# A change to a kernel

A Trainium2 kernel in raw Bass. Each change is traced through the code before it is run; then its result is given, and at the end why.

## The inputs

From the reference program:

~~~python
kernel_name = 'mk_conv_preact_d4_conv_nhwc128_r2_e324a9'
~~~

The reference program's inputs, by name, type and shape:

~~~text
x: float32 [1, 256, 256, 64]
L0_conv_mask: float32 [1, 256, 256]
L0_conv_norm_w: float32 [64]
L0_conv_norm_b: float32 [64]
L0_conv_w_left: float32 [64, 64]
L0_conv_w_right: float32 [64, 64]
L0_conv_w_lgate: float32 [64, 64]
L0_conv_w_rgate: float32 [64, 64]
L0_conv_w_ogate: float32 [64, 64]
L0_conv_onorm_w: float32 [64]
L0_conv_onorm_b: float32 [64]
L0_conv_w_out: float32 [64, 64]
L1_conv_norm_a: float32 [64]
L1_conv_norm_b: float32 [64]
L1_conv_Wl: float32 [64, 64]
L1_conv_bl: float32 [64]
L1_conv_Wr: float32 [64, 64]
L1_conv_br: float32 [64]
L1_conv_Wlg: float32 [64, 64]
L1_conv_blg: float32 [64]
L1_conv_Wrg: float32 [64, 64]
L1_conv_brg: float32 [64]
L1_conv_Wog: float32 [64, 64]
L1_conv_bog: float32 [64]
L1_conv_on_a: float32 [64]
L1_conv_on_b: float32 [64]
L1_conv_Wo: float32 [64, 64]
L1_conv_bo: float32 [64]
L2_conv_mask: float32 [1, 256, 256]
L2_conv_w_a_p: float32 [64, 64]
L2_conv_b_a_p: float32 [64]
L2_conv_w_a_g: float32 [64, 64]
L2_conv_b_a_g: float32 [64]
L2_conv_w_b_p: float32 [64, 64]
L2_conv_b_b_p: float32 [64]
L2_conv_w_b_g: float32 [64, 64]
L2_conv_b_b_g: float32 [64]
L2_conv_w_g: float32 [64, 64]
L2_conv_b_g: float32 [64]
L2_conv_w_z: float32 [64, 64]
L2_conv_b_z: float32 [64]
L2_conv_ln_in_scale: float32 [64]
L2_conv_ln_in_bias: float32 [64]
L2_conv_ln_out_scale: float32 [64]
L2_conv_ln_out_bias: float32 [64]
L3_conv_ln_in_g: float32 [64]
L3_conv_ln_in_b: float32 [64]
L3_conv_ln_out_g: float32 [64]
L3_conv_ln_out_b: float32 [64]
L3_conv_Wl: float32 [64, 64]
L3_conv_bl: float32 [64]
L3_conv_Wr: float32 [64, 64]
L3_conv_br: float32 [64]
L3_conv_Wo: float32 [64, 64]
L3_conv_bo: float32 [64]
L3_conv_Wlg: float32 [64, 64]
L3_conv_blg: float32 [64]
L3_conv_Wrg: float32 [64, 64]
L3_conv_brg: float32 [64]
L3_conv_Wog: float32 [64, 64]
L3_conv_bog: float32 [64]
~~~

## The kernel

This version passes the check below. Parts that the changes do not touch are left out, as marked.

~~~python
from contextlib import ExitStack
import concourse.bass as bass
from concourse import mybir
F32 = mybir.dt.float32
BF16 = mybir.dt.bfloat16
F16 = mybir.dt.float16
ALU = mybir.AluOpType
ACT = mybir.ActivationFunctionType
P = 128
N = 256
C = 64
HALF = 32
NT = N // P
BLK = 16
COLS = 2048
NCH = N * N // 2 // COLS
# ... lines 17 to 29 left out
K_CENTER, K_MEAN, K_GROUP, K_IDENT, K_DROP, K_LAST, K_SIDE, K_CENTER_OUT, K_END = \
# ... lines 31 to 36 left out
def pipeline(eng, rounds, per, *stages):
# ... lines 38 to 41 left out
    with eng.Fori(1, rounds) as i:
# ... lines 43 to 49 left out
def build(nc, x_in, masks, consts, params, out):
    ctx = ExitStack()
    with ctx:
# ... lines 53 to 55 left out
        def sem(name):
            s = Sem(ctx.enter_context(nc.semaphore(name)))
            sems.append(s)
            return s
        XT = nc.dram_tensor("XT", [NT, 8, P, COLS], F32).ap()
        XH = nc.dram_tensor("XH", [NT, 4, C, 8, 8, 256], F16).ap()
        XHA = nc.dram_tensor("XHA", [4, C, NT, N // 2, P], F16).ap()
        OS = nc.dram_tensor("OS", [NT, N // 16, P, 2, 256], F32).ap()
        LR = sb("LR", [P, NT, C, N])
        LRb = LR[:, :, :, :].rearrange("p t c m -> p (t c m)").bitcast(BF16)[:, 0:NT * C * N] \
            .rearrange("p (t c m) -> p t c m", t=NT, c=C)
        flat = LR[:, :, :, :].rearrange("p t c m -> p (t c m)")
        class Arena:
            def __init__(self, at=0):
                self.at = at
            def take(self, cols):
                v = flat[:, self.at:self.at + cols]
                self.at += cols
                assert self.at <= NT * C * N
                return v
        kept0 = sb("kept0", [P, HALF * N])
        obuf = [kept0[:, i * 16 * 256:(i + 1) * 16 * 256] for i in range(2)]
        first_home = sb("first_home", [P, COLS])[:, :]
        fourth_home = sb("fourth_home", [P, COLS], F16)
        squares_out = sb("squares_out", [P, COLS], BF16)
        xh_homes = [first_home, obuf[0][:, 0:COLS], obuf[0][:, COLS:2 * COLS]]
        xh_b = [[v[:, at:at + COLS // 2].bitcast(F16) for at in (0, COLS // 2)] for v in xh_homes]
        xh_b += [[fourth_home[:, :], squares_out[:, :].bitcast(F16)]]
        squares = [sb(f"squares{i}", [P, 4 * N]) for i in range(2)]
        rings = [[sb(f"{name}s", [P, 2 * BANK])[:, :], square[:, :]] for name, square in zip(("sig", "msg"), squares)]
        sig, msg = ([v[:, i * 256:(i + 1) * 256].rearrange("p (c m) -> p c m", c=C) for v in ring for i in range(4)]
                    for ring in rings)
        sum1 = sb("sum1", [P, NT, 2 * N])
        sum2 = sb("sum2", [P, NT, 2 * N])
        mask_sb = sb("mask_sb", [P, NT, N])
        kst = sb("kst", [P, K_END])
        prms = [sb(f"prm{i}", [P, W_END]) for i in range(2)]
        halves_of_w = [[sb(f"w{name}{i}", [P, 320], F16) for name in ("high", "low")] for i in range(2)]
        wogs = [[sb(f"wog{i}{part}", [P, P], F16) for part in range(2)] for i in range(2)]
        cen = sb("cen", [P, P])
        wout_cs = [sb(f"wout_c{i}", [P, P]) for i in range(2)]
        small = sb("small", [P, 16])
        stats = sb("stats", [P, 4 * NCH, 6])
        shift = small[:, 15:16]
        unscales = [small[:, i:i + 1] for i in (11, 13)]
        bias_cs = [small[:, i:i + 1] for i in (12, 14)]
        ones1 = sb("ones1", [1, P])
        ident_low = sb("ident_low", [P, P], BF16)
        eps1 = sb("eps1", [P, 1])
        epso = sb("epso", [P, 1])
        epsx = sb("epsx", [P, 1])
        banks = [ctx.enter_context(nc.psum_tensor(f"bank{i}", [P, GW], F32)) for i in range(4)]
        def bank(i):
            return banks[i // 2][:, (i % 2) * BANK:(i % 2 + 1) * BANK]
        loaded = [sem(f"loaded{i}") for i in range(3)]
        landed = [sem(f"landed{i}") for i in range(4)]
        loaded_xh = [sem(f"loaded_xh{i}") for i in range(4)]
        loaded_xt = [sem(f"loaded_xt{i}") for i in range(5)]
        stored = [sem(f"stored{i}") for i in range(4)]
# ... lines 115 to 120 stand in the diff
        late_folded = sem("late_folded")
        centered = sem("centered")
        variance = sem("variance")
        squared = sem("squared")
        logged = sem("logged")
        rooted = sem("rooted")
        normed = sem("normed")
        highs_ready = sem("highs_ready")
        lows_ready = sem("lows_ready")
        projected = sem("projected")
        gates_ready = sem("gates_ready")
        gates_masked = sem("gates_masked")
        gate_masked_v = sem("gate_masked_v")
        products_ready = sem("products_ready")
        contracted = sem("contracted")
        copied = sem("copied")
        copied_v = sem("copied_v")
        channel_sums = sem("channel_sums")
        sums_taken = sem("sums_taken")
        squares_ready = sem("squares_ready")
        summed = sem("summed")
        sums_cleared = sem("sums_cleared")
        turned = sem("turned")
        gate_projected = sem("gate_projected")
        out_projected = sem("out_projected")
        turned_back = sem("turned_back")
        scaled = sem("scaled")
        gate_ready = sem("gate_ready")
        tokens_ready = sem("tokens_ready")
        mean_off = sem("mean_off")
        gated_ready = sem("gated_ready")
        x_ready = sem("x_ready")
        stats_taken = sem("stats_taken")
        summed_up = sem("summed_up")
        moment = sem("moment")
        normalized = sem("normalized")
        weights = sem("weights")
        folded = sem("folded")
        tick = sem("tick")
        def advance(*counts):
            for sem_, n in counts:
                sem_.n += n
        K = lambda c, rows=P: kst[0:rows, c:c + P]
        def vector_of(number):
            return lambda i, rows=P: prms[number % 2][0:rows, W_VEC + i:W_VEC + i + 1]
        def load_parameters(sp, number):
            sp.dma_start(prms[number % 2][:, :], params[number]).then_inc(prep.s, 16)
            if LAYERS[number]["masked"]:
                sp.dma_start(mask_sb[:, :, :], masks[number // 2]).then_inc(prep.s, 16)
        def unrolled(steps, *stages):
            for k in range(steps + max(lag for _, lag in stages)):
                for run, lag in stages:
                    if 0 <= k - lag < steps:
                        run(k - lag)
# ... lines 175 to 199 left out
        xt_chunks = [flat[:, (4 + h) * COLS:(5 + h) * COLS] for h in range(2)] + [obuf[1][:, COLS:2 * COLS]]
        def load_xt_chunk(sp, n, h):
            sp.dma_start(xt_chunks[h], pair_chunk(XT, n // 8, n % 8)).then_inc(loaded[h].s, 16)
        def load_xh_chunk(sp, n, h, k_is_b):
            for s in range(2):
                sp.dma_start(xh_cols(xh_b[h][s], k_is_b), xh_rows(n, s, k_is_b)).then_inc(landed[h].s, 16)
        def fold(number):
# ... lines 207 to 222 left out
            def project_pe(pe):
                pe.wait_ge(folded.s, folded.n + (6 if late else 5))
                for cols, drop, blast_, last_ in ((slice(0, 256), K(K_DROP, C), blast, K(K_LAST, 1)),
# ... lines 226 to 231 left out
                if late:
                    pe.matmul(centered_w, K(K_CENTER_OUT), wout_w, start=True, stop=True)
                    pe.matmul(biased_w, w_out, vec(V_OB), start=True, stop=True).then_inc(late_folded.s, 1)
            def turn_pe(pe):
                pe.wait_ge(weights.s, weights.n + 4)
                pe.transpose(most_row, most, K(K_IDENT)).then_inc(weights.s, 1)
            def spread_pe(pe):
                pe.wait_ge(weights.s, weights.n + 6)
                pe.matmul(most_all, ones1[0:1, :], small[0:1, 9:10], start=True, stop=True).then_inc(weights.s, 1)
            def on_act(act):
                act.wait_ge(weights.s, weights.n + 2)
                act.activation(magnitudes, wproj, ACT.Abs).then_inc(weights.s, 1)
            def start(dve):
                dve.tensor_scalar(wfold, w_cat, vec(V_NW, C), None, ALU.mult).then_inc(folded.s, 1)
                dve.tensor_scalar(blast, K(K_LAST, C), vec(V_NB, C), None, ALU.mult).then_inc(folded.s, 1)
                dve.tensor_scalar(by_row(blast_gate), by_channel(K(K_LAST, C)), vec(V_NB, C), None, ALU.mult) \
                    .then_inc(folded.s, 1)
                dve.tensor_copy(by_row(drop_gate), by_channel(K(K_DROP, C))).then_inc(folded.s, 1)
                dve.tensor_copy(by_row(last_gate), by_channel(K(K_LAST, C))).then_inc(folded.s, 1)
                if late:
                    dve.tensor_scalar(wout_w, w_out, vec(V_OW), None, ALU.mult).then_inc(folded.s, 1)
            def copy(dve):
                dve.wait_ge(weights.s, weights.n + 1)
                dve.tensor_copy(wproj, projected_w).then_inc(weights.s, 1)
            def greatest(dve):
                dve.wait_ge(weights.s, weights.n + 3)
                dve.reduce_max(most, magnitudes, mybir.AxisListType.X).then_inc(weights.s, 1)
            def row(dve):
                if late:
                    dve.wait_ge(late_folded.s, late_folded.n + 1)
                    dve.tensor_copy(wout_c[:, :], centered_w).then_inc(late_folded.s, 1)
                    dve.tensor_tensor(bias_c, biased_w, vec(V_BO), ALU.add).then_inc(late_folded.s, 1)
                dve.wait_ge(weights.s, weights.n + 5)
                dve.reduce_max(small[0:1, 9:10], most_row, mybir.AxisListType.X).then_inc(weights.s, 1)
            def rest(dve):
                dve.wait_ge(weights.s, weights.n + 7)
                dve.tensor_scalar(most, most_all, 1e-30, 1.0 / W_SCALE, ALU.max, ALU.mult) \
                    .then_inc(weights.s, 1)
                dve.wait_ge(weights.s, weights.n + 8)
                dve.reciprocal(scale, most).then_inc(weights.s, 1)
                dve.wait_ge(weights.s, weights.n + 9)
                dve.tensor_scalar(most, scale, X_SCALE, None, ALU.mult).then_inc(weights.s, 1)
                dve.tensor_scalar(wproj, wproj, scale, None, ALU.mult).then_inc(weights.s, 1)
                dve.wait_ge(weights.s, weights.n + 11)
                dve.reciprocal(unscale, most).then_inc(weights.s, 1)
                dve.tensor_copy(whigh[:, :], wproj).then_inc(weights.s, 1)
                dve.wait_ge(weights.s, weights.n + 13)
                dve.tensor_tensor(wlow[:, :], wproj, whigh[:, :], ALU.subtract).then_inc(weights.s, 1)
                dve.wait_ge(weights.s, weights.n + 14)
                for part, w in enumerate((whigh, wlow)):
                    dve.tensor_tensor(wog[part][:, :].rearrange("p (s h) -> p h s", s=2),
                                      w[:, 256:320].unsqueeze(2).broadcast_to([P, C, 2]),
                                      kst[:, K_SIDE:K_SIDE + 2].unsqueeze(1).broadcast_to([P, C, 2]),
                                      ALU.mult).then_inc(weights.s, 1)
            return project_pe, turn_pe, spread_pe, on_act, start, copy, greatest, row, rest
        def advance_fold(number):
            advance((weights, 16), (folded, 5))
            if not LAYERS[number]["gate_first"]:
# ... lines 290 to 302 stand in the diff
            sp.dma_start(e_n[h].rearrange("p (s f) -> p s f", s=2),
                         x_nat[ut, :, :, bass.ds(vb * 1024, 1024)]).then_inc(landed[h].s, 16)
        with nc.Block() as block:
            @block.sync
            def _(sp):
                for h in range(4):
                    load_x(sp, h)
                for s in sems:
                    sp.sem_inc(s.s, CREDIT)
            @block.scalar
            def _(act):
                act.dma_start(kst[:, :], consts).then_inc(prep.s, 16)
                load_parameters(act, 0)
            @block.vector
            def _(dve):
                dve.memset(eps1[:, :], EPS)
# ... lines 319 to 345 stand in the diff
                    turn(t)
                    if t == 10:
                        fold_project(pe)
                    if t == 20:
                        fold_turn(pe)
                    if t == 28:
                        fold_spread(pe)
            @block.scalar
# ... lines 354 to 363 stand in the diff
                    if q == 3 and n < FROM_DRAM:
                        act.wait_ge(enter_copied.s, enter_copied.n + t + 1)
                        act.dma_start(pair_chunk(XT, n // 8, n % 8), e_t[h]).then_inc(stored[h].s, 16)
                for t in range(4 * NCH):
                    copy(t)
                    if t == 15:
                        fold_act(act)
            @block.vector
# ... lines 372 to 383 stand in the diff
                def prepare_weights(t):
                    if t == 8:
                        dve.wait_ge(prep.s, prep.n + 48)
                        fold_start(dve)
                    if t == 9:
                        dve.tensor_copy(ident_low[:, :], K(K_IDENT))
                    if t == 14:
                        fold_copy(dve)
                    if t == 18:
                        fold_greatest(dve)
                    if t == 25:
                        fold_row(dve)
# ... lines 396 to 405 stand in the diff
            from_sums, sum_of_x = number > 0, LAYERS[number - 1]["gate_first"]
            total, squared_total = small[:, 8:9], small[:, 9:10]
            with nc.Block() as block:
                @block.tensor
                def _(pe):
                    pe.wait_ge(step.s, step.n + 1)
                    pe.matmul(bank(0)[:, 0:1], K(K_GROUP), mean, start=True, stop=True).then_inc(step.s, 1)
                    pe.wait_ge(step.s, step.n + 4)
                    pe.matmul(bank(1)[:, 0:1], K(K_GROUP), second, start=True, stop=True).then_inc(step.s, 1)
                    pe.wait_ge(step.s, step.n + 8)
                    pe.matmul(bank(2)[:, 0:1], K(K_CENTER), b, start=True, stop=True).then_inc(step.s, 1)
                @block.scalar
                def _(act):
                    act.preload_act_table_set("natural_log_exp_and_others")
                    act.wait_ge(step.s, step.n + 5)
                    act.activation(logarithm, bank(1)[:, 0:1], ACT.Ln, bias=eps1[:, :]).then_inc(step.s, 1)
                    act.wait_ge(step.s, step.n + 6)
                    act.activation(a, logarithm, ACT.Exp, scale=-0.5).then_inc(step.s, 1)
                @block.vector
                def _(dve):
                    if from_sums:
                        dve.reduce_sum(total, stats[:, :, 0:1].rearrange("p t o -> p (t o)"),
                                       mybir.AxisListType.X).then_inc(summed_up.s, 1)
                        dve.reduce_sum(squared_total, stats[:, 0:NCH + 3, 1:2].rearrange("p t o -> p (t o)"),
                                       mybir.AxisListType.X).then_inc(summed_up.s, 1)
                        dve.wait_ge(summed_up.s, summed_up.n + 1)
                        if sum_of_x:
                            dve.tensor_scalar(mean, total, 1.0 / TOKENS, None, ALU.mult).then_inc(step.s, 1)
                            dve.tensor_scalar(dev, total, 1.0 / TOKENS, shift, ALU.mult, ALU.add) \
                                .then_inc(summed_up.s, 1)
                        else:
                            dve.tensor_scalar(mean, total, 1.0 / TOKENS, shift, ALU.mult, ALU.subtract) \
                                .then_inc(step.s, 1)
                            dve.tensor_scalar(dev, total, 1.0 / TOKENS, None, ALU.mult).then_inc(summed_up.s, 1)
                        dve.wait_ge(summed_up.s, summed_up.n + 3)
                        dve.scalar_tensor_tensor(second, dev, -1.0, dev, ALU.mult, ALU.mult).then_inc(summed_up.s, 1)
                        dve.wait_ge(summed_up.s, summed_up.n + 4)
                        dve.scalar_tensor_tensor(var, squared_total, 1.0 / TOKENS, second, ALU.mult, ALU.add) \
                            .then_inc(summed_up.s, 1)
                        dve.wait_ge(summed_up.s, summed_up.n + 5)
                    else:
                        dve.bn_aggr(small[:, 0:2], stats[:, :, :].rearrange("p t f -> p (t f)")).then_inc(step.s, 1)
                    dve.wait_ge(step.s, step.n + 2)
                    dve.tensor_tensor(dev, mean, bank(0)[:, 0:1], ALU.subtract).then_inc(step.s, 1)
                    dve.wait_ge(step.s, step.n + 3)
                    dve.scalar_tensor_tensor(second, dev, dev, var, ALU.mult, ALU.add).then_inc(step.s, 1)
                    dve.wait_ge(step.s, step.n + 7)
                    dve.tensor_scalar(b, bank(0)[:, 0:1], a, -1.0, ALU.mult, ALU.mult).then_inc(step.s, 1)
                    dve.tensor_scalar(cen[:, :], K(K_CENTER), a, None, ALU.mult).then_inc(step.s, 1)
                    dve.wait_ge(step.s, step.n + 10)
                    dve.tensor_copy(cb, bank(2)[:, 0:1]).then_inc(step.s, 1)
                    dve.tensor_scalar(shift, mean, -1.0, None, ALU.mult)
            advance((step, 11))
            if from_sums:
                advance((summed_up, 5))
        def norm(block, number, layer):
            ar = Arena(6 * COLS)
            xa = xt_chunks
            high, low = ([obuf[1][:, i * COLS // 2:(i + 1) * COLS // 2].bitcast(F16), ar.take(COLS // 2).bitcast(F16),
                          v[:, :, :].rearrange("p t n -> p (t n)").bitcast(F16)] for i, v in enumerate((sum1, sum2)))
            sq, yc, lnv, rs = ([ar.take(GW) for _ in range(k)] for k in (3, 2, 2, 3))
            yc = [v[:, :] for v in squares] + yc
            from_dram = FROM_DRAM if number == 0 else NCH
# ... lines 469 to 471 left out
            def _(sp):
                def store(n, h):
                    sp.wait_ge(lows_ready.s, lows_ready.n + 2 * n + 2)
                    sp.sem_inc(tick.s, 1)
                    for part, v in enumerate((high[h], low[h])):
                        store_xh(sp, n, part, v, k_is_b, stored[h])
                for h in range(4):
                    sp.wait_ge(stored[h].s, stored[h].n)
                def store_entered(c):
                    sp.dma_start(pair_chunk(XT, c // 8, c % 8), entered(c)).then_inc(stored[3].s, 16)
                load_xt_chunk(sp, 2, 2)
                for n in range(NCH - 1):
# ... lines 484 to 490 left out
                    if n == NCH - 5:
                        for h, done in enumerate((3, 3, 2) if k_is_b else (1, 0, 3)):
                            sp.wait_ge(stored[h].s, stored[h].n + per * done)
                    if n == NCH - 3 and not k_is_b:
                        for h, done in enumerate((4, 1)):
                            sp.wait_ge(stored[h].s, stored[h].n + per * done)
# ... lines 497 to 501 left out
            def _(pe):
                def center(t):
                    n, u = divmod(t, 2)
# ... lines 505 to 520 left out
                def vary(t):
                    pe.wait_ge(squared.s, squared.n + t + 1)
                    pe.wait_ge(logged.s, logged.n + t)
                    for u in range(2):
                        last = pe.matmul(banks[3][:, u * BANK:(u + 1) * BANK], K(K_MEAN),
# ... lines 526 to 534 left out
            def _(act):
                def square(t):
                    act.wait_ge(centered.s, centered.n + t + 1)
                    act.wait_ge(variance.s, variance.n + t - 2)
                    act.activation(sq[t % 3], banks[(t + 1) % 3][:, :], ACT.Square, bias=cb).then_inc(squared.s, 1)
                def root(t):
                    act.wait_ge(variance.s, variance.n + t + 1)
                    act.wait_ge(rooted.s, rooted.n + t - 1)
                    act.activation(lnv[t % 2], banks[3][:, :], ACT.Ln, bias=epsx[:, :],
                                   scale=1.0 / X_SCALE ** 2).then_inc(logged.s, 1)
                    act.wait_ge(logged.s, logged.n + t + 1)
                    act.wait_ge(normed.s, normed.n + t - 2)
                    act.activation(rs[t % 3], lnv[t % 2], ACT.Exp, scale=-0.5).then_inc(rooted.s, 1)
                for h in range(4):
                    act.wait_ge(stored[h].s, stored[h].n)
                square(0)
                for t in range(tiles):
                    if t + 1 < tiles:
                        square(t + 1)
                    root(t)
            @block.vector
            def _(dve):
# ... lines 557 to 560 left out
                def halve(t):
# ... lines 562 to 565 left out
                    if t % 2 == 0:
                        dve.wait_ge(stored[h].s, stored[h].n + per * (t // 6))
# ... lines 568 to 570 left out
                for h in range(4):
                    dve.wait_ge(stored[h].s, stored[h].n)
# ... lines 573 to 577 left out
            advance(*((loaded[h], 16 * len(range(h, from_dram, 3))) for h in range(3)), (stored[3], 16 * (NCH - from_dram)),
                    *((stored[h], per * len(range(h, NCH, 3))) for h in range(3)),
# ... lines 580 to 582 left out
        def project(block, number, layer, half):
# ... lines 584 to 596 left out
            def _(sp):
                if half == 1:
                    sp.wait_ge(summed.s, summed.n)
                if half == 0:
                    for h in range(3):
                        sp.wait_ge(stored[h].s, stored[h].n)
                with sp.Fori(1, NCH // 4) as i:
                    for h in range(4):
                        n = 4 * i + h
                        sp.wait_ge(projected.s, projected.n + 4 * each * n - 12 * each)
                        sp.sem_inc(tick.s, 1)
                        load_xh_chunk(sp, n, h, k_is_b)
            @block.tensor
            def _(pe):
# ... lines 611 to 626 left out
                with pe.Fori(0, NCH // 4) as i:
                    for h in range(4):
                        pe.wait_ge(landed[h].s, landed[h].n + 32 * i + 32)
# ... lines 630 to 687 left out
                def _(pool):
                    with pool.Fori(0, NCH // 4) as i:
                        for h in range(4):
                            for g in by_pool:
                                group = 32 * i + 8 * h + g
                                kt, m = where(4 * i + h, g)
                                pool.wait_ge(gates_ready.s, gates_ready.n + group + 1)
                                if half == 1 and g >= 4:
                                    pool.wait_ge(summed.s, summed.n)
                                pool.wait_ge(products_ready.s, products_ready.n + group - 7)
                                pool.tensor_tensor(msg[g], sig[g],
                                                   mask_sb[:, kt, bass.ds(m, 4)].unsqueeze(1).broadcast_to([P, C, 4]),
                                                   ALU.mult).then_inc(gates_masked.s, 1)
            @block.vector
            def _(dve):
                if half == 0:
                    dve.wait_ge(stored[1].s, stored[1].n)
                    dve.wait_ge(stored[3].s, stored[3].n)
# ... lines 706 to 738 left out
            advance(*((landed[h], 8 * NCH) for h in range(4)), (projected, 4 * each * NCH), (gates_ready, 4 * each * NCH),
                    (products_ready, 4 * each * NCH))
            if masked:
                advance((gates_masked, 6 * NCH), (gate_masked_v, 2 * NCH))
        slot = lambda c: flat[:, c * COLS:(c + 1) * COLS]
        def halves(c):
            return [slot(c)[:, part * COLS // 2:(part + 1) * COLS // 2].bitcast(F16) for part in range(2)]
# ... lines 746 to 762 left out
        def kept(half, ut, low):
            if low:
                v = flat[:, (8 + 2 * ut) * COLS:(10 + 2 * ut) * COLS] if half == 0 else kept0[:, ut * 4096:(ut + 1) * 4096]
# ... lines 766 to 771 left out
        def load_os(sp, layer, homes, c):
            ut, vb = at(c)
            sp.dma_start(homes.os[c % 4].rearrange("p (s f) -> p s f", s=2),
                         OS[ut, vb::8, :, :, :].rearrange("s p q f -> p s (q f)")) \
                .then_inc(landed[c % 4].s, 16)
# ... lines 777 to 789 left out
        def contract(block, number, layer):
            src = LR
            off_a, off_b = (0, HALF) if layer["left_a"] else (HALF, 0)
            hold = [o[:, :] for o in obuf]
# ... lines 794 to 800 left out
            def _(pe):
                pe.wait_ge(products_ready.s, products_ready.n)
                for e, (piece, g) in enumerate(parts):
                    ut, cq = divmod(piece, 2)
                    if more and e == 4:
                        fold_project(pe)
                    if more and e == 7:
                        fold_turn(pe)
                    if more and e == 9:
                        fold_spread(pe)
                    if e >= 3:
                        pe.wait_ge(copied.s, copied.n + e - 2)
                    for c in range(4):
                        ch = 16 * cq + 4 * g + c
                        for kt in range(NT):
                            last = pe.matmul(banks[e % 3][:, c * N:(c + 1) * N],
                                             src[:, kt, off_a + ch, ut * P:(ut + 1) * P],
                                             src[:, kt, off_b + ch, :], start=kt == 0, stop=kt == NT - 1)
                    last.then_inc(contracted.s, 1)
            @block.scalar
            def _(act):
                for e, (piece, g) in enumerate(parts):
                    if more and e == 6:
                        fold_act(act)
                    if piece >= 2 and g == 0:
                        act.wait_ge(stored[piece % 2].s, stored[piece % 2].n + 16)
                        act.wait_ge(summed.s, summed.n + 4 * 4 * (piece - 1))
                    act.wait_ge(contracted.s, contracted.n + e + 1)
                    act.activation(by_channel[piece % 2][:, 4 * g:4 * g + 4, :, :],
                                   banks[e % 3][:, :].rearrange("p (c v r) -> p c v r", c=4, r=16),
                                   ACT.Copy).then_inc(copied.s, 1)
                    act.wait_ge(copied.s, copied.n + e + 1)
                    if e >= 2:
                        act.wait_ge(summed.s, summed.n + 4 * (e - 1))
                    act.activation(squares[e % 2][:, :].rearrange("p (c v r) -> p c v r", c=4, r=16),
                                   by_channel[piece % 2][:, 4 * g:4 * g + 4, :, :],
                                   ACT.Square).then_inc(squares_ready.s, 1)
            @block.vector
            def _(dve):
                dve.wait_ge(stored[2].s, stored[2].n)
# ... lines 841 to 874 left out
            def _(sp):
                if more:
                    load_parameters(sp, number + 1)
                for piece in range(4):
                    ut, cq = divmod(piece, 2)
                    if piece == 3:
                        sp.wait_ge(stored[0].s, stored[0].n + 32)
                        sp.wait_ge(summed.s, summed.n + 4 * 4 * 3)
                        for h in (1, 2):
                            load_xh_chunk(sp, h, h, layer["k_is_b"])
                    sp.wait_ge(copied.s, copied.n + 4 * (piece + 1))
                    sp.dma_start(OS[ut, :, :, cq, :].rearrange("v p f -> p v f"),
                                 hold[piece % 2].rearrange("p (v f) -> p v f", v=16)) \
                        .then_inc(stored[piece % 2].s, 16)
                    if piece < 2:
                        load_xh_chunk(sp, 3 * piece, 3 * piece, layer["k_is_b"])
                sp.wait_ge(stored[0].s, stored[0].n + 32)
            advance((contracted, 16), (copied, 16), (squares_ready, 16), (summed, 64), (stored[0], 32), (stored[1], 32),
                    (sums_cleared, 2))
            if more:
                advance((prep, 32 if LAYERS[number + 1]["masked"] else 16))
                advance_fold(number + 1)
        def contract_low(block, number, layer, half):
# ... lines 898 to 942 left out
            def _(act):
                act.preload_act_table_set("natural_log_exp_and_others")
                for e, (ut, g) in enumerate(parts):
                    if half == 0 and e == 6:
                        fold_act(act)
                    if half == 1 and e == 11:
                        root(act, 0)
                        act.preload_act_table_set("sigmoid_and_others")
                    if e % 2 == 0:
                        act.wait_ge(contracted.s, contracted.n + e + 1)
                        act.activation(result(e), by_channels(banks[0][:, :]), ACT.Copy).then_inc(copied.s, 1)
                        act.wait_ge(copied.s, copied.n + e // 2 + 1)
                    else:
                        act.wait_ge(copied_v.s, copied_v.n + e // 2 + 1)
                    if e >= 2:
                        act.wait_ge(summed.s, summed.n + 2 * (e - 1))
                    act.activation(by_channels(squares[e % 2][:, :]), result(e), ACT.Square).then_inc(squares_ready.s, 1)
            @block.vector
            def _(dve):
# ... lines 962 to 980 left out
                if half == 0:
                    dve.wait_ge(stored[2].s, stored[2].n)
# ... lines 983 to 1018 left out
            def _(sp):
                if half == 0:
                    load_parameters(sp, number + 1)
                    sp.wait_ge(contracted.s, contracted.n + 1)
                    for h in range(4):
                        load_xh_chunk(sp, h, h, layer["k_is_b"])
                else:
                    sp.wait_ge(contracted.s, contracted.n + 8)
                    load_xh(sp, layer, homes, 0)
                    load_xt(sp, homes, 0)
                    load_xt(sp, homes, 1)
                    sp.wait_ge(contracted.s, contracted.n + 16)
                    for c in range(1, len(homes.xh)):
                        load_xh(sp, layer, homes, c)
                    for c in range(2, len(homes.xt)):
                        load_xt(sp, homes, c)
            advance((contracted, 16), (copied, 8), (copied_v, 8), (channel_sums, 16), (sums_taken, 2),
                    (squares_ready, 16), (summed, 32))
            if half == 0:
                advance((sums_cleared, 1), (prep, 32 if LAYERS[number + 1]["masked"] else 16))
                advance_fold(number + 1)
        def contract_kept(block, number, layer):
# ... lines 1041 to 1045 left out
            def _(pe):
                pe.wait_ge(products_ready.s, products_ready.n)
                for e, (ut, g) in enumerate(parts):
                    if e >= 3:
                        pe.wait_ge(copied.s, copied.n + e - 2)
                    for c in range(4):
                        for kt in range(NT):
                            last = pe.matmul(banks[e % 3][:, c * N:(c + 1) * N],
                                             src[:, kt, off_a + 4 * g + c, ut * P:(ut + 1) * P],
                                             src[:, kt, off_b + 4 * g + c, :], start=kt == 0, stop=kt == NT - 1)
                    last.then_inc(contracted.s, 1)
            @block.scalar
            def _(act):
                act.preload_act_table_set("natural_log_exp_and_others")
                for e, (ut, g) in enumerate(parts):
                    if e == 11:
                        root(act, 0)
                        act.preload_act_table_set("sigmoid_and_others")
                    act.wait_ge(contracted.s, contracted.n + (e + 1 if ut == 0 else e // 2 * 2 + 2))
                    act.activation(keep[ut][:, 4 * g:4 * g + 4, :], banks[e % 3][:, :].rearrange("p (c j) -> p c j", c=4),
                                   ACT.Copy).then_inc(copied.s, 1)
                    act.wait_ge(copied.s, copied.n + e + 1)
                    if e >= 2:
                        act.wait_ge(summed.s, summed.n + 4 * (e - 1))
                    act.activation(squares[e % 2][:, :].rearrange("p (c j) -> p c j", c=4),
                                   keep[ut][:, 4 * g:4 * g + 4, :], ACT.Square).then_inc(squares_ready.s, 1)
# ... lines 1072 to 1103 left out
            def _(sp):
                for h in range(2):
                    sp.wait_ge(stored[h].s, stored[h].n)
                sp.wait_ge(contracted.s, contracted.n + 10)
                load_os(sp, layer, homes, 0)
                load_os(sp, layer, homes, 1)
                load_xh(sp, layer, homes, 0)
                load_xt(sp, homes, 0)
                sp.wait_ge(contracted.s, contracted.n + 12)
                load_xh(sp, layer, homes, 1)
                load_xt(sp, homes, 1)
                sp.wait_ge(contracted.s, contracted.n + 14)
                load_os(sp, layer, homes, 2)
                load_os(sp, layer, homes, 3)
                if len(homes.xt) > 2:
                    load_xt(sp, homes, 2)
                sp.wait_ge(contracted.s, contracted.n + 16)
                for c in range(2, len(homes.xh)):
                    load_xh(sp, layer, homes, c)
                for c in range(3, len(homes.xt)):
                    load_xt(sp, homes, c)
            advance((contracted, 16), (copied, 16), (squares_ready, 16), (summed, 64))
# ... lines 1126 to 1168 left out
        def normalize_chunk(dve, layer, homes, c):
            ut, vb = at(c)
            by, op, done = (sum1, ALU.subtract, mean_off) if layer["gate_first"] else (sum2, ALU.mult, normalized)
# ... lines 1172 to 1175 left out
            if not low:
                dve.wait_ge(landed[c % 4].s, landed[c % 4].n + 16 * (c // 4) + 16)
            dve.tensor_tensor(to[:, :, 0:HALF, :], of_chunk(0) if low else wide(homes.os[c % 4]),
                              token(by, c, HALF), op).then_inc(done.s, 1)
            dve.tensor_tensor(to[:, :, HALF:C, :], of_chunk(1), token(by, c, HALF), op).then_inc(done.s, 1)
        def finish(block, number, layer):
# ... lines 1182 to 1201 left out
            def _(sp):
                def store(c):
                    ut, vb = at(c)
                    if end:
                        sp.wait_ge(tokens_ready.s, tokens_ready.n + 4 * c + 4)
                        sp.dma_start(out_nat[ut, :, :, vb * 1024:(vb + 1) * 1024],
                                     nat[c % 2].rearrange("p (s f) -> p s f", s=2)).then_inc(stored[c % 4].s, 16)
                    else:
                        sp.wait_ge(x_ready.s, x_ready.n + 4 * c + 4)
                        sp.dma_start(pair_chunk(XT, ut, vb), x_of(c)).then_inc(stored[c % 4].s, 16)
                for c in range(NCH + 2):
# ... lines 1213 to 1227 left out
                    if not end and c >= 2 and c + ahead < NCH:
                        sp.wait_ge(stored[(c - 2) % 4].s, stored[(c - 2) % 4].n + 16 * ((c - 2) // 4) + 16)
                        sp.wait_ge(stats_taken.s, stats_taken.n + c - 1)
                        load_xt(sp, homes, c + ahead)
                if not end:
                    for h in range(2):
                        sp.wait_ge(stored[h].s, stored[h].n + 16)
# ... lines 1235 to 1238 left out
                if end:
                    for h in range(4):
                        sp.wait_ge(stored[h].s, stored[h].n + 4 * NCH)
            @block.tensor
            def _(pe):
                def turn(t):
                    c, q = divmod(t, 4)
# ... lines 1246 to 1254 left out
                    for j in range(4):
                        last = pe.transpose(by_token(turn_bank(t))[:, :, j, :],
                                            n_t[c % len(nrm)][:, :, 4 * q + j], K(K_IDENT))
                    last.then_inc(turned.s, 1)
                def out_gate(t):
                    c, q = divmod(t, 4)
# ... lines 1261 to 1273 left out
                def turn_back(t):
                    pe.wait_ge(x_ready.s, x_ready.n + t + 1)
                    pe.wait_ge(tokens_ready.s, tokens_ready.n + t - 1)
                    for j in range(4):
                        last = pe.transpose(bank(t % 2)[:, j * P:(j + 1) * P],
                                            homes.xo[:, (4 * (t % 4) + j) * P:(4 * (t % 4) + j + 1) * P], K(K_IDENT))
# ... lines 1280 to 1287 left out
                unrolled(tiles, (turn, 0), (out_gate, 0), (project_out, PO), *([(turn_back, TB)] if end else []))
            @block.scalar
            def _(act):
# ... lines 1291 to 1302 left out
                def back(t):
                    c, q = divmod(t, 4)
                    if q == 0 and c >= 2:
                        act.wait_ge(stored[(c - 2) % 4].s, stored[(c - 2) % 4].n + 16 * ((c - 2) // 4) + 16)
# ... lines 1307 to 1310 left out
                def square(t):
                    c, q = divmod(t, 4)
# ... lines 1313 to 1331 left out
                unrolled(tiles, (second_root, 0), (scale_shift, 0), (sigmoid, 0), *([] if end else [(square, SL)]),
                         *([(back, TBA)] if end else []))
            @block.gpsimd
            def _(pool):
# ... lines 1336 to 1341 left out
                def add(t):
                    c, q = divmod(t, 4)
# ... lines 1344 to 1354 left out
                if gate_first:
                    unrolled(NCH - 1, (second_moments, 0), (normalize, 0))
                else:
                    unrolled(tiles, (second_moments, 0), (add, 0))
            @block.vector
            def _(dve):
# ... lines 1361 to 1376 left out
                def add(t):
                    c, q = divmod(t, 4)
# ... lines 1379 to 1392 left out
                if gate_first:
                    unrolled(tiles, (gate, GL), (add, AL), (normalize, 0))
                else:
                    unrolled(tiles, (normalize, 0), (gate_late, GL))
            for h in range(4):
                advance((landed[h], 0 if low else 4 * NCH), (loaded_xh[h], 8 * NCH),
                        (stored[h], 4 * NCH))
            advance(*((loaded_xt[h], 16 * len(range(h, NCH, 5))) for h in range(5)))
            advance((turned, 4 * NCH), (gate_projected, 4 * NCH), (out_projected, 4 * NCH), (scaled, 4 * NCH),
                    (gate_ready, 4 * NCH), (gated_ready, 4 * NCH), (x_ready, 4 * NCH), (moment, 8 + MOMENTS),
                    (normalized, NCH if gate_first else 2 * NCH))
            if gate_first:
                advance((mean_off, 2 * NCH))
            if end:
                advance((turned_back, 4 * NCH), (tokens_ready, 4 * NCH))
            else:
                advance((stats_taken, NCH + 3))
# ... lines 1410 to 1424 left out
def constants():
# ... lines 1426 to 1433 left out
    k[:, K_IDENT:K_IDENT + P] = np.eye(P)
# ... lines 1435 to 1491 left out
~~~

## The check

Each version is built for the chip and then run in the instruction-level simulator with its race detector on. The run must end, and the outputs must be finite and agree with the reference within bounds. A version can fail by a data race, a semaphore race, a deadlock, NaN or inf, wrong values, a read of memory that it has not written, or a refusal by the build. The simulator fills memory that was never written with NaN and refuses most reads of bytes that still belong to an earlier tile.

## Change 1, to the kernel above

~~~diff
--- before.py
+++ after.py
@@ -115,6 +115,7 @@
         prep = sem("prep")
         step = sem("step")
         enter_paired = sem("enter_paired")
+        enter_pooled = sem("enter_pooled")
         enter_turned = sem("enter_turned")
         enter_copied = sem("enter_copied")
         enter_counted = sem("enter_counted")
@@ -290,13 +291,13 @@
                 advance((folded, 1), (late_folded, 3))
         ar = Arena(6 * COLS)
         e_n = xt_chunks[0:2] + [ar.take(COLS) for _ in range(2)]
-        e_x = [ar.take(COLS) for _ in range(2)]
-        e_t = [o[:, 0:COLS] for o in obuf]
+        e_x = [ar.take(COLS) for _ in range(4)]
+        e_t = [o[:, i * COLS:(i + 1) * COLS] for i in range(2) for o in obuf]
         pairs_kept = [flat[:, c * COLS:(c + 2) * COLS] for c in (0, 2, 12, 14)]
         x_kept = [v[:, i * COLS:(i + 1) * COLS] for v in pairs_kept for i in range(2)]
         FROM_DRAM = NCH - len(x_kept)
         def entered(n):
-            return e_t[n % 2] if n < FROM_DRAM else x_kept[n - FROM_DRAM]
+            return e_t[n % 4] if n < FROM_DRAM else x_kept[n - FROM_DRAM]
         x_nat = x_in.rearrange("o (t a) (s v) c -> t (o a) s (v c)", t=NT, s=2)
         def load_x(sp, h, n=None):
             ut, vb = (0, h) if n is None else n
@@ -319,27 +320,39 @@
                 dve.memset(ones1[:, :], 1.0)
                 dve.memset(epsx[:, :], EPS / X_SCALE ** 2)
         fold_project, fold_turn, fold_spread, fold_act, fold_start, fold_copy, fold_greatest, fold_row, fold_rest = fold(0)
+        def on_pool(n):
+            return n % 3 == 2
+        def wait_for_pair(eng, n):
+            if on_pool(n):
+                eng.wait_ge(enter_pooled.s, enter_pooled.n + n // 3 + 1)
+            else:
+                eng.wait_ge(enter_paired.s, enter_paired.n + n + 1 - (n + 1) // 3)
+        def pair_up(eng, n, done):
+            eng.wait_ge(landed[n % 4].s, landed[n % 4].n + 16 * (n // 4) + 16)
+            eng.wait_ge(enter_turned.s, enter_turned.n + 4 * n - 12)
+            eng.tensor_copy(e_x[n % 4].rearrange("p (v s c) -> p s v c", s=2, c=C),
+                            e_n[n % 4].rearrange("p (s v c) -> p s v c", s=2, c=C)).then_inc(done.s, 1)
         with nc.Block() as block:
             @block.sync
             def _(sp):
                 for n in range(4, NCH):
-                    sp.wait_ge(enter_paired.s, enter_paired.n + n - 3)
+                    wait_for_pair(sp, n - 4)
                     load_x(sp, n % 4, (n // 8, n % 8))
                 for h in range(2):
-                    sp.wait_ge(stored[h].s, stored[h].n + 64)
+                    sp.wait_ge(stored[h].s, stored[h].n + 32)
                 for h in range(2):
-                    sp.wait_ge(enter_paired.s, enter_paired.n + NCH - 3 + h)
+                    wait_for_pair(sp, NCH - 4 + h)
                     load_xt_chunk(sp, h, h)
             @block.tensor
             def _(pe):
                 def turn(t):
                     n, q = divmod(t, 4)
                     if q == 0:
-                        pe.wait_ge(enter_paired.s, enter_paired.n + n + 1)
+                        wait_for_pair(pe, n)
                     pe.wait_ge(enter_copied.s, enter_copied.n + t - 5)
                     for j in range(4):
                         last = pe.transpose(bank(t % 6).rearrange("p (g j r) -> p g j r", g=8, j=4)[:, :, j, :],
-                                            e_x[n % 2][:, (4 * q + j) * P:(4 * q + j + 1) * P], K(K_IDENT))
+                                            e_x[n % 4][:, (4 * q + j) * P:(4 * q + j + 1) * P], K(K_IDENT))
                     last.then_inc(enter_turned.s, 1)
                 pe.wait_ge(prep.s, prep.n + 48)
                 for t in range(4 * NCH):
@@ -354,10 +367,10 @@
             def _(act):
                 def copy(t):
                     n, q = divmod(t, 4)
-                    h = n % 2
+                    h = n % 4
                     if q == 0 and n < FROM_DRAM:
-                        act.wait_ge(stored[h].s, stored[h].n + 16 * (n // 2))
-                        act.wait_ge(enter_counted.s, enter_counted.n + 4 * n - 4)
+                        act.wait_ge(stored[h].s, stored[h].n + 16 * (n // 4))
+                        act.wait_ge(enter_counted.s, enter_counted.n + 4 * n - 12)
                     act.wait_ge(enter_turned.s, enter_turned.n + t + 1)
                     act.activation(pair_cols(entered(n), q), bank(t % 6).rearrange("p (g f) -> p g f", g=8),
                                    ACT.Copy).then_inc(enter_copied.s, 1)
@@ -372,12 +385,8 @@
             def _(dve):
                 def pair(t):
                     n, q = divmod(t, 4)
-                    if q == 0:
-                        dve.wait_ge(landed[n % 4].s, landed[n % 4].n + 16 * (n // 4) + 16)
-                        dve.wait_ge(enter_turned.s, enter_turned.n + 4 * n - 4)
-                        dve.tensor_copy(e_x[n % 2].rearrange("p (v s c) -> p s v c", s=2, c=C),
-                                        e_n[n % 4].rearrange("p (s v c) -> p s v c", s=2, c=C)) \
-                            .then_inc(enter_paired.s, 1)
+                    if q == 0 and not on_pool(n):
+                        pair_up(dve, n, enter_paired)
                 def count(t):
                     dve.wait_ge(enter_copied.s, enter_copied.n + t + 1)
                     dve.bn_stats(stats[:, t, :], pair_cols(entered(t // 4), t % 4)).then_inc(enter_counted.s, 1)
@@ -396,10 +405,15 @@
                     if t == 33:
                         fold_rest(dve)
                 unrolled(4 * NCH, (pair, 0), (count, 4), (prepare_weights, 0))
+            @block.gpsimd
+            def _(pool):
+                for n in range(NCH):
+                    if on_pool(n):
+                        pair_up(pool, n, enter_pooled)
         advance((prep, 48))
         advance_fold(0)
-        advance(*((landed[h], 4 * NCH) for h in range(4)), (stored[0], 4 * NCH), (stored[1], 4 * NCH),
-                (enter_paired, NCH), (enter_turned, 4 * NCH), (enter_copied, 4 * NCH), (enter_counted, 4 * NCH))
+        advance(*((landed[h], 4 * NCH) for h in range(4)), *((stored[h], 32) for h in range(4)),
+                (enter_paired, NCH - NCH // 3), (enter_pooled, NCH // 3), (enter_turned, 4 * NCH), (enter_copied, 4 * NCH), (enter_counted, 4 * NCH))
         def prepare(number, layer):
             mean, var = small[:, 0:1], small[:, 1:2]
             dev, second, logarithm, a, b, cb = (small[:, i:i + 1] for i in range(2, 8))
~~~

### Trace

1. Hunks in diff order.
   - New semaphore `enter_pooled`.
   - `e_x` grows from 2 to 4 chunks of the Arena in LR. `e_t` grows from 2 to 4 chunks of `obuf`. `entered(n)` uses `n % 4`.
   - Helpers `on_pool`, `wait_for_pair` and `pair_up` are new.
   - sync: load waits go through `wait_for_pair`, and the stored wait goes from 64 to 32.
   - tensor: it waits by `wait_for_pair` and reads `e_x[n % 4]`.
   - scalar: `h = n % 4`, with new stored and counted thresholds.
   - vector: it skips the chunks of the pool engine. A gpsimd program is added.
   - The closing `advance` now covers stored[0..3] with 32 each, paired with 11 and pooled with 5.

2. Sizes. NCH = 256·256/2/2048 = 16, and `flat` is 32768 columns, or 16 slots of COLS. `xt_chunks[0:2]` are slots 4 and 5, and `Arena(6 * COLS)` gives `e_n` slots 6 and 7, then `e_x` slots 8, 9, 10, 11. `pairs_kept` holds slots 0-3 and 12-15. Slot 11 ends at 12·2048, exactly where `pairs_kept` resumes, so nothing overlaps. FROM_DRAM = 16 − 8 = 8. No allocation is added.

3. `e_t` order: for i=0, obuf[0] and obuf[1] columns 0:2048; for i=1, obuf[0] and obuf[1] columns 2048:4096. Each obuf is 16·256 = 4096 columns, so the four are disjoint. `e_t[3]` is the same memory as `xt_chunks[2]`. Inside the entering block only `load_xt_chunk(sp, h, h)` for h 0 and 1 runs, into slots 4 and 5, so `xt_chunks[2]` is not written there.

4. Does norm overwrite `e_t[3]` while a store of chunk 7 still reads it? Norm's sync program runs `for h in range(4): sp.wait_ge(stored[h].s, stored[h].n)` before `load_xt_chunk(sp, 2, 2)`. Stored[3] receives chunks 3 and 7, 32 in all, and `advance` moves its n by 32, so the wait needs both stores complete. The same wait on stored[2] orders the read of XT chunk 2 after its store. The bn_stats reads of `e_t[3]` lie in an earlier Block. Likewise eps1 is memset by vector in one block, with no increment on the memset itself, and used by scalar in `prepare` in a later block.

5. Counts in `wait_for_pair`. Pool chunks are 2, 5, 8, 11, 14, five of them = NCH//3. Vector takes 11 = 16 − 5.
   - n=0: paired ≥ 1 − 0 = 1. n=1: 2 − 0 = 2. n=3: 4 − 1 = 3, matching chunks 0, 1, 3.
   - n=7: 8 − 2 = 6 (0, 1, 3, 4, 6, 7). n=12: 13 − 4 = 9. n=15: 16 − 5 = 11.
   - Pool: n=2 gives 1, n=8 gives 3, n=14 gives 5.
   
   Each threshold is exactly the number of that engine's copies up to n. Each semaphore has one in-order incrementing engine, so no foreign increment can meet a wait.

6. Can two consecutive pool copies hurt each other? The Trainium skill (GPSIMD Engine Reference) warns that Q7 cores are not synchronised between consecutive instructions. Here pool copies only read `e_n`, which DMA wrote, and write `e_x`, which PE reads; no pool copy reads another's output. Completion increments gate all consumers. The operands are SBUF fp32 with free dims 2, 16, 64, and no PSUM is touched.

7. Reuse of `e_x[n % 4]`: `pair_up` waits `enter_turned.n + 4 * n - 12`. For n=4 that is 4, all four turns of chunk 0. For n=5 it is 8 and for n=15 it is 48, the turns through chunk 11. Turns of chunk n−4 were themselves ordered behind its pair copy, so a vector copy following a pool copy in one slot is ordered through PE.

8. Reuse of `e_n[n % 4]`: load n waits for pair n−4. Load 6 waits pooled ≥ 1 and load 7 waits paired ≥ 3. Landed[2] reaches 32 only after pool has used chunk 2, so the 16-per-chunk landed thresholds are met only by their own loads. At the tail, slots 4 and 5 were last read by chunks 12 and 13, and `wait_for_pair(sp, NCH - 4 + h)` waits paired ≥ 9 and ≥ 10. That covers them.

9. Stores and copies. Chunks 0..7 give each stored[h] two stores, 32. Scalar at n=4 waits stored[0] ≥ 16 and counted ≥ 4, the four bn_stats of chunk 0; at n=7, stored[3] ≥ 16 and counted ≥ 16, all through chunk 3. At n=8 and later the target is `x_kept`, used once. Sync's 32 on stored[0] and stored[1] covers XT chunks 0 and 1 before they are read back. Only one store per semaphore is in flight, because store n+4 follows the wait for store n.

10. Is there a cycle? Vector at step 14 (`fold_copy`) needs PE past turn(10), which needs pool's chunk 2 (landed[2], turned ≥ −4) and copied ≥ 5. Scalar stops after copy(15) for that fold_copy, while vector needs only copied ≥ 11 at step 14. Vector step 18 needs copied ≥ 15 and `fold_act`; both come. Scalar at t=28 needs counted ≥ 16, reached at vector step 19, whose pair work needs turned ≥ 4 at most. PE turn(20) needs pool chunk 5, whose wait is turned ≥ 8. Pool waits on nothing from vector except through loads, and load 5 needs only vector's chunk 1. Every chain descends to earlier chunks.

11. Negative offsets reach −12 at n=0 (turned and counted). Semaphores start with `CREDIT`, which `enter_pooled` also gets by joining `sems`. The value of CREDIT is in the left-out lines. A credit below 12 would make these waits negative, and nothing printed shows that.

12. Fold scratch lies in left-out lines. The same fold runs inside `contract`, where both obufs and LR are live, so the newly used slots are unlikely to hold it. PSUM banks and turn lags do not change.

13. Weighing: no fault is met in the printed lines. The riskiest new access is `e_t[3]` sharing bytes with `xt_chunks[2]`, closed by norm's wait on all four `stored` with n advanced by 32. The remaining doubt is the size of CREDIT. The forecast is a pass.

Verdict before the run: it passes the check (chance of passing: 90 in 100).

### Result

The version passed the check.

## Why change 1 passed

A near version was refused by the build:

~~~text
AssertionError: matmul: the stationary operand (lhsT) lowers to [[32768, 128], [1024, 2], [1, 64]], which must be a [K, M] pattern with exactly one free dimension (got 3 dims including the partition dim); slice or rearrange lhsT so its free dims merge (the compiler back end: "RHS AP can only have one free dimension")
  line 1481, in kernel: build(nc, *aps, out)
  line 331, in build: @block.tensor
  line 345, in _: turn(t)
  line 340, in turn: last = pe.transpose(bank(t % 6).rearrange("p (g j r) -> p g j r", g=8, j=4)[:, :, j, :],
~~~

From that version to this one (the hunks that bear on the fault; 3 others are left out):

~~~diff
--- before.py
+++ after.py
@@ -290,4 +292,5 @@
         ar = Arena(6 * COLS)
         e_n = xt_chunks[0:2] + [ar.take(COLS) for _ in range(2)]
+        e_x = [ar.take(COLS) for _ in range(4)]
         e_t = [o[:, i * COLS:(i + 1) * COLS] for i in range(2) for o in obuf]
         pairs_kept = [flat[:, c * COLS:(c + 2) * COLS] for c in (0, 2, 12, 14)]
@@ -318,14 +321,26 @@
                 dve.memset(epsx[:, :], EPS / X_SCALE ** 2)
         fold_project, fold_turn, fold_spread, fold_act, fold_start, fold_copy, fold_greatest, fold_row, fold_rest = fold(0)
+        def on_pool(n):
+            return n % 3 == 2
+        def wait_for_pair(eng, n):
+            if on_pool(n):
+                eng.wait_ge(enter_pooled.s, enter_pooled.n + n // 3 + 1)
+            else:
+                eng.wait_ge(enter_paired.s, enter_paired.n + n + 1 - (n + 1) // 3)
+        def pair_up(eng, n, done):
+            eng.wait_ge(landed[n % 4].s, landed[n % 4].n + 16 * (n // 4) + 16)
+            eng.wait_ge(enter_turned.s, enter_turned.n + 4 * n - 12)
+            eng.tensor_copy(e_x[n % 4].rearrange("p (v s c) -> p s v c", s=2, c=C),
+                            e_n[n % 4].rearrange("p (s v c) -> p s v c", s=2, c=C)).then_inc(done.s, 1)
         with nc.Block() as block:
             @block.sync
             def _(sp):
                 for n in range(4, NCH):
-                    sp.wait_ge(enter_turned.s, enter_turned.n + 4 * n - 12)
+                    wait_for_pair(sp, n - 4)
                     load_x(sp, n % 4, (n // 8, n % 8))
                 for h in range(2):
                     sp.wait_ge(stored[h].s, stored[h].n + 32)
                 for h in range(2):
-                    sp.wait_ge(enter_turned.s, enter_turned.n + 4 * (NCH - 4 + h) + 4)
+                    wait_for_pair(sp, NCH - 4 + h)
                     load_xt_chunk(sp, h, h)
             @block.tensor
@@ -334,10 +349,9 @@
                     n, q = divmod(t, 4)
                     if q == 0:
-                        pe.wait_ge(landed[n % 4].s, landed[n % 4].n + 16 * (n // 4) + 16)
-                    x = e_n[n % 4].rearrange("p (s v c) -> p v s c", s=2, c=C)
+                        wait_for_pair(pe, n)
                     pe.wait_ge(enter_copied.s, enter_copied.n + t - 5)
                     for j in range(4):
                         last = pe.transpose(bank(t % 6).rearrange("p (g j r) -> p g j r", g=8, j=4)[:, :, j, :],
-                                            x[:, 4 * q + j, :, :], K(K_IDENT))
+                                            e_x[n % 4][:, (4 * q + j) * P:(4 * q + j + 1) * P], K(K_IDENT))
                     last.then_inc(enter_turned.s, 1)
                 pe.wait_ge(prep.s, prep.n + 48)
~~~

The place that could have broken is the operand of `pe.transpose`. The near version took it straight from `e_n[n % 4]`, viewed as `p v s c` and indexed at `4 * q + j`. That left s=2 with step 1024 and c=64 with step 1, which cannot merge. The build's message prints this, `[[32768, 128], [1024, 2], [1, 64]]`, and demands "exactly one free dimension". The rule comes from the message.

This version keeps `e_x[n % 4][:, (4 * q + j) * P:(4 * q + j + 1) * P]`: 128 adjacent columns, one free dimension. The reordering is done beforehand by the `tensor_copy` in `pair_up`, where Vector or Pool takes the three free dimensions 2, 16, 64.

The extra hop needs ordering, and the counts supply it. Vector copies 11 chunks and Pool 5. `wait_for_pair` asks for exactly the copies up to n: paired 1, 2, 3 for chunks 0, 1, 3 and pooled 1 for chunk 2. A slot of `e_x` is rewritten only after `4 * n - 12` turns, all those through chunk n−4. The deeper `e_t` ring is safe into `norm` because its sync program first waits on all four `stored`, each advanced by 32.

The trace in hindsight. The forecast was right. Steps 5, 7, 8 and 9 carry it with recounted thresholds, and step 4 closes the `e_t[3]` reuse. Step 10 has one false sentence: "Pool waits on nothing from vector except through loads". Pool's chunk 5 also waits turned ≥ 8, and those turns need Vector's copies of chunks 0 and 1 through `wait_for_pair(pe, n)`. The dependency still points to earlier chunks, so no cycle follows. Step 6 checked the copies' operands, but no step checked the free dimensions of the transpose operand, the near version's fault. Step 11 rested on the left-out CREDIT and step 12 guessed at left-out fold scratch. The pass settles both for the simulator; a chip was not run.

To carry over. When a staging copy before a `pe.transpose` is kept or dropped, work out the operand's pattern and check that it has exactly one free dimension, then match each copying engine's semaphore count to the chunks it handles.
